# A change to a kernel

A Trainium2 kernel in raw Bass. Each change is traced through the code before it is run; then its result is given, and at the end why.

## The inputs

From the reference program:

~~~python
kernel_name = 'mk_adaln_d1_jaxref_r4_f33fa8'
_drawn_inputs = setup_inputs
def setup_inputs(seed: int=0):
    np.random.seed(seed)
    _w = jnp.asarray
    def _L0_attn_setup():
        import jax, jax.numpy as jnp
        import numpy as np
        B, T, C, H = (4, 1024, 512, 16)
        Dh = C // H
        def _feature_map(x):
            return jax.nn.elu(x) + 1.0
        key = jax.random.key(seed)
        ks = jax.random.split(key, 7)
        s = 0.02
        return {'x': jax.random.normal(ks[0], (B, T, C), dtype=jnp.float32), 'cos': jax.random.uniform(ks[1], (T, Dh), dtype=jnp.float32), 'sin': jax.random.uniform(ks[2], (T, Dh), dtype=jnp.float32), 'Wq': jax.random.normal(ks[3], (C, C), dtype=jnp.float32) * s, 'Wk': jax.random.normal(ks[4], (C, C), dtype=jnp.float32) * s, 'Wv': jax.random.normal(ks[5], (C, C), dtype=jnp.float32) * s, 'Wo': jax.random.normal(ks[6], (C, C), dtype=jnp.float32) * s}
    _L0_attn_in = _L0_attn_setup()
    def _L0_ffn_setup():
        import jax, jax.numpy as jnp
        import numpy as np
        IN_F, OUT_F = (512, 512)
        N_EXPERTS, RANK, TOP_K = (8, 128, 2)
        key = jax.random.key(seed)
        k_x, k_r, k_a, k_b = jax.random.split(key, 4)
        hidden_states = jax.random.normal(k_x, (4, 1024, IN_F), dtype=jnp.float32)
        router_w = jax.random.normal(k_r, (IN_F, N_EXPERTS), dtype=jnp.float32) * IN_F ** (-0.5)
        Wa = jax.random.normal(k_a, (N_EXPERTS, IN_F, RANK), dtype=jnp.float32) * IN_F ** (-0.5)
        Wb = jax.random.normal(k_b, (N_EXPERTS, RANK, OUT_F), dtype=jnp.float32) * RANK ** (-0.5)
        return {'hidden_states': hidden_states, 'router_w': router_w, 'Wa': Wa, 'Wb': Wb}
    _L0_ffn_in = _L0_ffn_setup()
    _L0_c = _w((lambda *s: np.random.randn(*s).astype(np.float32) * 0.05)(2, 512))
    _L0_wmod = _w((lambda *s: np.random.randn(*s).astype(np.float32) * 0.05)(512, 6 * 512) * 512 ** (-0.5))
    _d = {'L0_attn_x': _L0_attn_in['x'], 'L0_attn_cos': _L0_attn_in['cos'], 'L0_attn_sin': _L0_attn_in['sin'], 'L0_attn_Wq': _L0_attn_in['Wq'], 'L0_attn_Wk': _L0_attn_in['Wk'], 'L0_attn_Wv': _L0_attn_in['Wv'], 'L0_attn_Wo': _L0_attn_in['Wo'], 'L0_ffn_router_w': _L0_ffn_in['router_w'], 'L0_ffn_Wa': _L0_ffn_in['Wa'], 'L0_ffn_Wb': _L0_ffn_in['Wb'], 'L0_c': _L0_c, 'L0_wmod': _L0_wmod}
    _x0 = _d['L0_attn_x']
    _d['L0_attn_x'] = jax.random.normal(jax.random.fold_in(jax.random.key(seed), 1), (2, 1024, 512), dtype=_x0.dtype)
    del _x0
    return _d
def setup_inputs(seed=0):
    import zlib
    import numpy as np
    out = dict(_drawn_inputs(seed))
    spreads = {}
    factors = {'L0_attn_Wq': 8.0, 'L0_attn_Wk': 8.0, 'L0_attn_Wv': 6.904, 'L0_attn_Wo': 7.57}
    for name, (base, spread) in spreads.items():
        noise = np.random.default_rng([zlib.crc32(name.encode()), seed]).standard_normal(out[name].shape)
        drawn = base * np.exp(spread * noise) if base else spread * noise
        out[name] = jnp.asarray(drawn.astype(out[name].dtype))
    for name, factor in factors.items():
        out[name] = (out[name] * factor).astype(out[name].dtype)
    return out
~~~

## The kernel

This version passes the check below. Parts that the changes do not touch are left out, as marked.

~~~python
from contextlib import ExitStack
import concourse.bass as bass
from concourse import mybir
ALU = mybir.AluOpType
ACT = mybir.ActivationFunctionType
AX = mybir.AxisListType
F32 = mybir.dt.float32
F32R = mybir.dt.float32r
U32 = mybir.dt.uint32
P = 128
LN_EPS = 1e-5
DEN_EPS = 1e-6
NORM_FLOOR = 1e-12
GATE_FLOOR = 0.25
KB = 1024
CA, SA, SB, CB, GA, GB = range(6)
IN_WMOD = [1, 0, 3, 4, 2, 5]
Q, K, V = range(3)
def adaln_block(nc, x, c_cols, wq, wk, wv, wo, router, wa, wb, wmod, out):
    TOK, C = x.shape
    B = c_cols.shape[2]
    E, R, _ = wb.shape
    KC = C // P
    NT = TOK // P
    TB = NT // B
    DH = 32
    H = C // DH
    NB = E * R // C
    EPB = E // NB
    assert C == 512 and R == P and E == 8 and NT * P == TOK and TB * B == NT and TB == KC * NB == 8 and B == 2
    x_t = x.rearrange("(n p) c -> p n c", p=P)
    out_t = out.rearrange("(n p) c -> p n c", p=P)
    def chunked(w):
        return w.rearrange("(k p) n -> p k n", p=P)
    BASE = 16512
    ROW = C * 4
    WQKV_AT = BASE
    WO_AT = WQKV_AT + 2 * 3 * KC * ROW
    XQ_AT = WO_AT + KC * ROW
    U_AT = XQ_AT + NT * ROW
    WA_AT = U_AT + 2 * B * KC * ROW
    MODS_AT = WA_AT + 2 * KC * NB * ROW
    STAGE_AT = MODS_AT + 6 * B * ROW
    SMALL_AT = STAGE_AT + 13 * ROW
    def at(name, shape, dt, offset):
        return nc.alloc_sbuf_tensor_at(name, shape, dt, offset=offset)
    w_hi = at("w_hi", [P, 3, KC, C], F32R, WQKV_AT)
    w_lo = at("w_lo", [P, 3, KC, C], F32R, WQKV_AT + 3 * KC * ROW)
    wb_hi = at("wb_hi", [P, E, C], F32R, WQKV_AT)
    wb_lo = at("wb_lo", [P, E, C], F32R, WQKV_AT + E * ROW)
    wo_f = at("wo_f", [P, KC, C], F32, WO_AT)
    sT_hi = at("sT_hi", [P, E, P], F32R, WO_AT)
    sT_lo = at("sT_lo", [P, E, P], F32R, WO_AT + 2 * ROW)
    xq = at("xq", [P, NT, C], F32, XQ_AT)
    m_hi = at("m_hi", [P, B, KC, C], F32R, U_AT)
    m_lo = at("m_lo", [P, B, KC, C], F32R, U_AT + B * KC * ROW)
    wa_hi = at("wa_hi", [P, KC, E * R], F32R, WA_AT)
    wa_lo = at("wa_lo", [P, KC, E * R], F32R, WA_AT + KC * NB * ROW)
    wmod_raw = at("wmod_raw", [P, 6, KC, C], F32, U_AT)
    raw = at("w_raw", [P, 3, KC, C], F32, WQKV_AT + 3 * KC * ROW)
    wb_raw = at("wb_raw", [P, E, C], F32, WQKV_AT + E * ROW)
    wa_raw = at("wa_raw", [P, KC, E * R], F32, WA_AT + KC * NB * ROW)
    mods = at("mods", [P, 6, B, C], F32, MODS_AT)
    def stage(name, n, dt=F32, rows=1, shape=None):
        return at(name, shape or [P, rows * C], dt, STAGE_AT + n * ROW)
    h = stage("h", 0)
    hT_hi = stage("hT_hi", 1, F32R)
    hT_lo = stage("hT_lo", 2, F32R)
    exp_k, relu_k = stage("exp_k", 3), stage("relu_k", 4)
    exp_q, relu_q = stage("exp_q", 5), stage("relu_q", 6)
    k_sb, v_sb = stage("k_sb", 7), stage("v_sb", 8)
    k_acc = stage("k_acc", 9)
    kv_sb = stage("kv_sb", 10)
    mod_acc = [stage("mod_acc0", 11), stage("mod_acc1", 12)]
    gate_sign, gate_mag = mod_acc
    qzT_hi, qzT_lo = stage("qzT_hi", 3, F32R), stage("qzT_lo", 4, F32R)
    s_sb = stage("s_sb", 7, rows=NB)
    q_ksum = at("q_ksum", [P, C], F32, MODS_AT + (SA * B + 0) * ROW)
    qz = at("qz", [P, C], F32, MODS_AT + (SA * B + 1) * ROW)
    square = at("square", [P, C], F32, MODS_AT + (GA * B + 0) * ROW)
    ffn = at("ffn", [P, C], F32, MODS_AT + (GA * B + 1) * ROW)
    small_end = [SMALL_AT]
    def small(name, shape, dt=F32):
        n = 1
        for d in shape[1:]:
            n *= d
        t = at(name, shape, dt, small_end[0])
        small_end[0] += -(-n * 4 // 32) * 32
        return t
    ident = small("ident", [P, P])
    ones = small("ones", [P, P])
    head_mask = small("head_mask", [P, P])
    router_raw = small("router_raw", [P, KC, E])
    router_2 = small("router_2", [P, KC, 2 * E], F32R)
    c_sb = small("c_sb", [P, KC, B])
    exp_c = small("exp_c", [P, KC, B])
# ... lines 97 to 123 left out
    with ExitStack() as ctx:
        banks = [ctx.enter_context(nc.psum_tensor(f"bank{n}", [P, C], F32)) for n in range(8)]
# ... lines 126 to 131 left out
        def sem(name):
            return ctx.enter_context(nc.semaphore(name))
# ... lines 134 to 140 left out
        c_exp, silu_step, silu_ready = sem("c_exp"), sem("silu_step"), sem("silu_ready")
        mod_step, mod_acc_ready, mod_mm, mod_ready = (sem(s) for s in ("mod_step", "mod_acc_ready", "mod_mm", "mod_ready"))
        gate_step, gates_ready, wo_gated = sem("gate_step"), sem("gates_ready"), sem("wo_gated")
        w_hi_ready, w_lo_ready = sem("w_hi_ready"), sem("w_lo_ready")
        router_hi_ready, router_ready = sem("router_hi_ready"), sem("router_ready")
        wa_hi_ready, wa_ready = sem("wa_hi_ready"), sem("wa_ready")
        wb_hi_ready, wb_ready = sem("wb_hi_ready"), sem("wb_ready")
        bn_ready, stats_ready, var_ready, rstd_ready = (sem(s) for s in ("bn_ready", "stats_ready", "var_ready", "rstd_ready"))
        scaled_ready, h_ready = sem("scaled_ready"), sem("h_ready")
# ... lines 150 to 164 left out
        sp_passed, pool_passed, dve_passed, act_passed, pe_passed = (
            sem(s) for s in ("sp_passed", "pool_passed", "dve_passed", "act_passed", "pe_passed"))
        def wait(eng, s, value):
            if not (isinstance(value, int) and value <= 0):
                eng.wait_ge(s, value)
        def wait_apart(eng, passed, s, value):
            wait(eng, s, value)
            if not isinstance(value, int):
                eng.sem_inc(passed, 1)
        def cols(j, width=P):
            return slice(j * width, (j + 1) * width)
        def f32(t):
            return t.bitcast(F32)
        LOGITS = 2 * P
        CONSTANTS = 6 + P // DH + E
# ... lines 180 to 182 left out
        def _(sp):
            def load_wmod(n):
                j = IN_WMOD[n]
                return sp.dma_start(wmod_raw[:, n, :, :], chunked(wmod[:, cols(j, C)]))
            def load_wo(b):
                return sp.dma_start(wo_f[:], chunked(wo)).then_inc(wo_in, 16)
# ... lines 189 to 194 left out
            sp.dma_start(xq[:, 1:TB, :], x_t[:, 1:TB, :]).then_inc(x_in[1], 16)
            for n in (SB, CB, GA, GB):
                load_wmod(n).then_inc(wmod_in[2], 16)
            load_wo(0)
# ... lines 199 to 203 left out
            def reload_x(n):
                sp.wait_ge(qz_ready, n + 1)
                sp.dma_start(xq[:, n, :], x_t[:, n, :]).then_inc(x_again, 16)
                wait_apart(sp, sp_passed, x_again, 16 * (n + 1))
            def store(n):
                sp.wait_ge(out_ready, n + 1)
                sp.dma_start(out_t[:, n, :], xq[:, n, :]).then_inc(out_done, 16)
# ... lines 211 to 213 left out
            LAG = 4
            with sp.Fori(1, LAG) as n:
                reload_x(n)
            with sp.Fori(LAG, NT) as n:
                reload_x(n)
                store(n - LAG)
            with sp.Fori(NT - LAG, NT) as n:
                store(n)
            sp.wait_ge(out_done, 16 * NT)
        @block.gpsimd
        def _(pool):
            nc.gpsimd.memset(ident[:], 1.0).then_inc(const_step, 1)
            pool.wait_ge(const_step, 1)
            nc.gpsimd.affine_select(out=ident[:], in_=ident[:], compare_op=ALU.is_equal, fill=0.0, base=0,
                                    pattern=[[-1, P]], channel_multiplier=1).then_inc(ident_ready, 1)
            pool.wait_ge(ident_ready, 1)
            pool.wait_ge(const_ready, CONSTANTS)
            def inverse_std(m):
                pool.wait_ge(stats_ready, m + 1)
                wait_apart(pool, pool_passed, h_ready, m)
                nc.gpsimd.tensor_scalar(var_eps[:], mean_var[:, 1:2], LN_EPS, None, ALU.add).then_inc(var_ready, 1)
                pool.wait_ge(var_ready, m + 1)
                nc.gpsimd.tensor_tensor(rstd[:], var_eps[:], minus_half[:], ALU.pow).then_inc(rstd_ready, 1)
            inverse_std(0)
            def add_k(i, first):
                pool.wait_ge(k_ready, i + 1)
                if first:
                    wait(pool, ksum_mm, i // TB)
                    nc.gpsimd.tensor_copy(k_acc[:], k_sb[:]).then_inc(k_added, 1)
                else:
                    pool.wait_ge(k_added, i)
                    nc.gpsimd.tensor_tensor(k_acc[:], k_acc[:], k_sb[:], ALU.add).then_inc(k_added, 1)
            def split_wa(t):
                here = cols(t, C) if isinstance(t, int) else bass.ts(t, C)
                hi, lo, src = (w[:].rearrange("p k n -> p (k n)")[:, here] for w in (wa_hi, wa_lo, wa_raw))
                nc.gpsimd.tensor_copy(hi, src).then_inc(wa_hi_ready, 1)
                wait_apart(pool, pool_passed, wa_hi_ready, t + 1)
                nc.gpsimd.tensor_tensor(lo, src, f32(hi), ALU.subtract).then_inc(wa_ready, 1)
            def gate_wo(b):
                pool.wait_ge(wo_in, 16 * (b + 1))
                pool.wait_ge(gates_ready, 2)
                nc.gpsimd.tensor_tensor(wo_f[:], wo_f[:], mods[:, GA, b, :].unsqueeze(1).broadcast_to((P, KC, C)),
                                        ALU.mult).then_inc(wo_gated, 1)
            for b in range(B):
                i = b * TB
                inverse_std(i + 1)
                add_k(i, True)
                if b == 1:
                    pool.wait_ge(wa_in, 16)
                    pool.wait_ge(mod_acc_ready, 6 * B)
                    split_wa(0)
                with pool.Fori(1, TB - 1) as t:
                    inverse_std(b * TB + t + 1)
                    add_k(b * TB + t, False)
                    if b == 1:
                        split_wa(t)
                i = b * TB + TB - 1
                if i + 1 < NT:
                    inverse_std(i + 1)
                gate_wo(b)
                add_k(i, False)
                if b == 1:
                    split_wa(TB - 1)
            def inverse_norm(n):
                pool.wait_ge(sq_ready, n + 1)
                wait_apart(pool, pool_passed, logits_ready, n)
                nc.gpsimd.tensor_scalar(sq_floor[:], sq_sum[:], NORM_FLOOR * NORM_FLOOR, None, ALU.max).then_inc(sq_floored, 1)
                pool.wait_ge(sq_floored, n + 1)
                nc.gpsimd.tensor_tensor(inv_norm[:], sq_floor[:], minus_half[:], ALU.pow).then_inc(norm_ready, 1)
            def add_ffn(n):
                pool.wait_ge(ffn_ready, n + 1)
                nc.gpsimd.tensor_tensor(xq[:, n, :], xq[:, n, :], ffn[:], ALU.add).then_inc(out_ready, 1)
            def step(i, has_prev, has_next):
                if has_next:
                    inverse_std(NT + i + 1)
                    inverse_norm(i + 1)
                if has_prev:
                    add_ffn(i - 1)
            inverse_std(NT)
            inverse_norm(0)
            step(0, False, True)
            with pool.Fori(1, NT - 3) as i:
                step(i, True, True)
            for i in range(NT - 3, NT):
# ... lines 298 to 300 left out
        def _(act):
            act.wait_ge(c_in, 16)
            nc.scalar.activation(exp_c[:], c_sb[:], ACT.Exp, scale=-1.0).then_inc(c_exp, 1)
            def split_w(j):
                act.wait_ge(w_in[j], 16)
                nc.scalar.activation(w_hi[:, j, :, :], raw[:, j, :, :], ACT.Copy).then_inc(w_hi_ready, 1)
            def spread_mod(u, bank, n, b):
                wait_apart(act, act_passed, mod_mm, u + 1)
                nc.scalar.activation(mods[:, n, b, :], mod_ps[bank][:], ACT.Identity,
                                     bias=mod_bias[:, bass.ds(n, 1)]).then_inc(mod_ready, 1)
            def split_hT(m, last_read=None):
                act.wait_ge(h_transposed, m + 1)
                if last_read is not None:
                    act.wait_ge(*last_read)
                nc.scalar.activation(hT_hi[:], hT_ps[:], ACT.Copy).then_inc(hT_hi_ready, 1)
# ... lines 316 to 322 left out
            def phi_parts_k(i):
                act.wait_ge(k_mm, i + 1)
                wait(act, k_ready, i)
                nc.scalar.activation(exp_k[:], k_ps[:], ACT.Exp)
                nc.scalar.activation(relu_k[:], k_ps[:], ACT.Relu).then_inc(k_parts, 1)
            def copy_v(i):
                act.wait_ge(v_mm, i + 1)
                wait(act, kv_mm, i)
                nc.scalar.activation(v_sb[:], v_ps[:], ACT.Copy).then_inc(v_ready, 1)
            def phi_parts_q(i):
                act.wait_ge(q_mm, i + 1)
                wait(act, q_ready, i)
                nc.scalar.activation(exp_q[:], q_ps[:], ACT.Exp)
                nc.scalar.activation(relu_q[:], q_ps[:], ACT.Relu).then_inc(q_parts, 1)
            def tile(i, u=None, n=None):
                phi_parts_k(i)
                if u is not None:
                    for e in range(B):
                        spread_mod(u + e, e, *(n[e] if isinstance(n, list) else (n, e)))
                copy_v(i)
                split_hT(i + 1, (q_mm, i + 1))
                phi_parts_q(i)
            def sum_k_out(b):
                act.wait_ge(ksum_mm, b + 1)
                act.wait_ge(h_ready, (b + 1) * TB)
                nc.scalar.activation(mods[:, CA, b, :], ksum_ps[:], ACT.Copy).then_inc(ksum_ready, 1)
            def split_m(b):
                for j in range(KC):
                    act.wait_ge(m_mm, b * KC + j + 1)
                    nc.scalar.activation(m_hi[:, b, j, :], m_ps[b][j][:], ACT.Copy).then_inc(m_hi_ready, 1)
            tile(0)
            tile(1, 2, [(CA, 1), (SA, 1)])
            with act.Fori(2, 6) as t:
                tile(t, 2 * t, t)
            for i in (TB - 2, TB - 1):
                tile(i)
            sum_k_out(0)
            split_m(0)
            with act.Fori(TB, NT - 1) as i:
                tile(i)
            def split_qz(n):
                act.wait_ge(qz_transposed, n + 1)
                wait(act, attn_mm, n)
                nc.scalar.activation(qzT_hi[:], t_ps[:], ACT.Copy).then_inc(qzT_hi_ready, 1)
            def square_sum(n):
                act.wait_ge(h_ready, NT + n + 1)
                wait(act, norm_ready, n)
                nc.scalar.activation(square[:], h[:], ACT.Square, accum_out=sq_sum[:]).then_inc(sq_ready, 1)
            def step(i, has_next, has_second):
                act.wait_ge(logit_T_mm, i + 1)
                nc.scalar.activation(logits_T[:], logit_ps[0:2 * E, 0:P], ACT.Copy).then_inc(logits_T_ready, 1)
                act.wait_ge(top2_step, TOP2 * i + 4)
                nc.scalar.activation(ratio[:], gap[:], ACT.Exp).then_inc(ratio_ready, 1)
                if has_second:
                    split_qz(i + 2)
                if has_next:
                    square_sum(i + 1)
                    split_hT(NT + i + 1)
                act.wait_ge(s_transposed, i + 1)
                for j in range(NB):
                    last = nc.scalar.activation(sT_hi[:, j * EPB:(j + 1) * EPB, :], sT_ps[j][:], ACT.Copy)
                last.then_inc(sT_hi_ready, 1)
# ... lines 385 to 396 left out
            for g in range(2):
                e = slice(g * E // 2, (g + 1) * E // 2)
                nc.scalar.activation(wb_hi[:, e, :], wb_raw[:, e, :], ACT.Copy).then_inc(wb_hi_ready, 1)
            with act.Fori(1, NT - 3) as i:
                step(i, True, True)
            for i in range(NT - 3, NT):
                step(i, i + 1 < NT, i + 2 < NT)
        @block.vector
        def _(dve):
# ... lines 406 to 418 left out
            dve.wait_ge(c_exp, 1)
            nc.vector.tensor_scalar(exp_c[:], exp_c[:], 1.0, None, ALU.add).then_inc(silu_step, 1)
            dve.wait_ge(silu_step, 1)
            nc.vector.reciprocal(exp_c[:], exp_c[:]).then_inc(silu_step, 1)
            dve.wait_ge(silu_step, 2)
            nc.vector.tensor_tensor(silu_c[:], exp_c[:], c_sb[:], ALU.mult).then_inc(silu_ready, 1)
            dve.wait_ge(silu_ready, 1)
            def mod_sum(u, bank, n, b):
                acc = mod_acc[bank]
                wait(dve, mod_mm, u - 1)
                nc.vector.tensor_scalar(acc[:], wmod_raw[:, n, 0, :], silu_c[:, 0, b:b + 1], None,
                                        ALU.mult).then_inc(mod_step, 1)
                for k in range(1, KC):
                    dve.wait_ge(mod_step, (KC - 1) * u + k)
                    last = nc.vector.scalar_tensor_tensor(out=acc[:], in0=wmod_raw[:, n, k, :], scalar=silu_c[:, k, b:b + 1],
                                                          in1=acc[:], op0=ALU.mult, op1=ALU.add)
                    last.then_inc(mod_step if k < KC - 1 else mod_acc_ready, 1)
            def floor_gate(g, n, b):
                gate = mods[:, n, b, :]
                nc.vector.tensor_scalar(gate_sign[:], gate, 0.0, 2.0, ALU.is_ge, ALU.mult).then_inc(gate_step, 1)
                dve.wait_ge(gate_step, 3 * g + 1)
                nc.vector.tensor_scalar(gate_sign[:], gate_sign[:], -1.0, None, ALU.add).then_inc(gate_step, 1)
                dve.wait_ge(gate_step, 3 * g + 2)
                nc.vector.tensor_tensor(gate_mag[:], gate, gate_sign[:], ALU.mult).then_inc(gate_step, 1)
                dve.wait_ge(gate_step, 3 * g + 3)
                nc.vector.scalar_tensor_tensor(out=gate, in0=gate_mag[:], scalar=GATE_FLOOR, in1=gate_sign[:],
                                               op0=ALU.max, op1=ALU.mult).then_inc(gates_ready, 1)
                dve.wait_ge(gates_ready, g + 1)
            def statistics(m, src):
                nc.vector.bn_stats(out=bn6[:], in_=src).then_inc(bn_ready, 1)
                dve.wait_ge(bn_ready, m + 1)
                wait_apart(dve, dve_passed, rstd_ready, m)
                nc.vector.bn_aggr(out=mean_var[:], in_=bn6[:]).then_inc(stats_ready, 1)
                dve.wait_ge(stats_ready, m + 1)
            def modulate(m, src, scale, shift):
                wait(dve, h_transposed, m)
                nc.vector.scalar_tensor_tensor(out=h[:], in0=src, scalar=mean_var[:, 0:1], in1=scale,
                                               op0=ALU.subtract, op1=ALU.mult).then_inc(scaled_ready, 1)
                dve.wait_ge(scaled_ready, m + 1)
                dve.wait_ge(rstd_ready, m + 1)
                nc.vector.scalar_tensor_tensor(out=h[:], in0=h[:], scalar=rstd[:, 0:1], in1=shift,
                                               op0=ALU.mult, op1=ALU.add).then_inc(h_ready, 1)
            def rest_of_hT(m):
                dve.wait_ge(hT_hi_ready, m + 1)
                nc.vector.tensor_tensor(hT_lo[:], hT_ps[:], f32(hT_hi[:]), ALU.subtract).then_inc(hT_lo_ready, 1)
            def rest_of_w(j, n):
                dve.wait_ge(w_hi_ready, n + 1)
                nc.vector.tensor_tensor(w_lo[:, j, :, :], raw[:, j, :, :], f32(w_hi[:, j, :, :]),
                                        ALU.subtract).then_inc(w_lo_ready, 1)
# ... lines 468 to 470 left out
            dve.wait_ge(x_in[0], 16)
            statistics(0, xq[:, 0, :])
            dve.wait_ge(mod_ready, 2)
            modulate(0, xq[:, 0, :], mods[:, CA, 0, :], mods[:, SA, 0, :])
            rest_of_w(K, 0)
            rest_of_hT(0)
            rest_of_w(V, 1)
            rest_of_w(Q, 2)
            def next_norm(i, b):
                statistics(i, xq[:, i, :])
                modulate(i, xq[:, i, :], mods[:, CA, b, :], mods[:, SA, b, :])
            def phi_k(i):
                dve.wait_ge(k_parts, i + 1)
                wait(dve, k_added, i)
                wait(dve, kv_mm, i)
                nc.vector.scalar_tensor_tensor(out=k_sb[:], in0=exp_k[:], scalar=1.0, in1=relu_k[:],
                                               op0=ALU.min, op1=ALU.add).then_inc(k_ready, 1)
            def phi_q(i):
                dve.wait_ge(q_parts, i + 1)
                nc.vector.scalar_tensor_tensor(out=xq[:, i, :], in0=exp_q[:], scalar=1.0, in1=relu_q[:],
                                               op0=ALU.min, op1=ALU.add).then_inc(q_ready, 1)
            def tile(i, b, u=None, n=None):
                next_norm(i + 1, b)
                units = [] if u is None else [(u + e, e, *(n[e] if isinstance(n, list) else (n, e))) for e in range(B)]
                if units:
                    mod_sum(*units[0])
                phi_k(i)
                if units:
                    mod_sum(*units[1])
                rest_of_hT(i + 1)
                phi_q(i)
            def mask_kv(b):
                dve.wait_ge(kv_mm, (b + 1) * TB)
                wait(dve, m_mm, b * KC)
                nc.vector.tensor_tensor(kv_sb[:].rearrange("p (j e) -> p j e", e=P),
                                        kv_ps[:].rearrange("p (j e) -> p j e", e=P),
                                        head_mask[:].unsqueeze(1).broadcast_to((P, KC, P)),
                                        ALU.mult).then_inc(kv_ready, 1)
            def rest_of_m(b):
                for j in range(KC):
                    dve.wait_ge(m_hi_ready, b * KC + j + 1)
                    nc.vector.tensor_tensor(m_lo[:, b, j, :], m_ps[b][j][:], f32(m_hi[:, b, j, :]),
                                            ALU.subtract).then_inc(m_ready, 1)
            dve.wait_ge(x_in[1], 16)
            tile(0, 0, 2, [(CA, 1), (SA, 1)])
            dve.wait_ge(wmod_in[2], 16 * 4)
            with dve.Fori(1, 5) as t:
                tile(t, 0, 2 * t + 2, t + 1)
            with dve.Fori(5, TB - 1) as t:
                tile(t, 0)
                dve.wait_ge(mod_ready, 6 * B)
                for e in range(B):
                    floor_gate(B * (t - 5) + e, t - 5 + GA, e)
                dve.sem_inc(dve_passed, 1)
            dve.wait_ge(router_in, 16)
            nc.vector.tensor_copy(router_2[:, :, 0:E], router_raw[:]).then_inc(router_hi_ready, 1)
            dve.wait_ge(router_hi_ready, 1)
            nc.vector.tensor_tensor(router_2[:, :, E:2 * E], router_raw[:], f32(router_2[:, :, 0:E]),
                                    ALU.subtract).then_inc(router_ready, 1)
            dve.wait_ge(x_in[2], 16)
            tile(TB - 1, 1)
            mask_kv(0)
            rest_of_m(0)
            with dve.Fori(TB, NT - 1) as i:
                tile(i, 1)
            def normalise_q(n):
                ksum = mods[:, CA, n // TB, :]
                wait(dve, q_ksum_ready, n)
                nc.vector.tensor_tensor(q_ksum[:], xq[:, n, :], ksum, ALU.mult).then_inc(q_ksum_ready, 1)
                dve.wait_ge(q_ksum_ready, n + 1)
                nc.vector.tensor_reduce(den[:], q_ksum[:].rearrange("p (h d) -> p h d", d=DH), AX.X,
                                        ALU.add).then_inc(den_step, 1)
                dve.wait_ge(den_step, 3 * n + 1)
                nc.vector.tensor_scalar(den_eps[:], den[:], DEN_EPS, None, ALU.add).then_inc(den_step, 1)
                dve.wait_ge(den_step, 3 * n + 2)
                nc.vector.reciprocal(z[:], den_eps[:]).then_inc(den_step, 1)
                dve.wait_ge(den_step, 3 * n + 3)
                wait(dve, qz_transposed, n)
                nc.vector.tensor_tensor(qz[:].rearrange("p (h d) -> p h d", d=DH),
                                        xq[:, n, :].rearrange("p (h d) -> p h d", d=DH),
                                        z[:].unsqueeze(2).broadcast_to((P, H, DH)), ALU.mult).then_inc(qz_ready, 1)
            def rest_of_qz(n):
                dve.wait_ge(qzT_hi_ready, n + 1)
                nc.vector.tensor_tensor(qzT_lo[:], t_ps[:], f32(qzT_hi[:]), ALU.subtract).then_inc(qzT_lo_ready, 1)
            def add_attention(n):
                dve.wait_ge(attn_mm, n + 1)
                dve.wait_ge(x_again, 16 * (n + 1))
                nc.vector.tensor_tensor(xq[:, n, :], xq[:, n, :], attn_ps[:], ALU.add).then_inc(x1_ready, 1)
                wait_apart(dve, dve_passed, x1_ready, n + 1)
            def norm_2(n, between=None):
                b = n // TB
                statistics(NT + n, xq[:, n, :])
                if between is not None:
                    rest_of_qz(between)
                wait(dve, sq_ready, n)
                modulate(NT + n, xq[:, n, :], mods[:, CB, b, :], mods[:, SB, b, :])
            def top2(n):
                base = TOP2 * n
                dve.wait_ge(logit_mm, n + 1)
                dve.wait_ge(norm_ready, n + 1)
                nc.vector.tensor_scalar(logit_lo[:], logit_ps[:, LOGITS + E:LOGITS + 2 * E], inv_norm[:, 0:1], None,
                                        ALU.mult).then_inc(top2_step, 1)
                dve.wait_ge(top2_step, base + 1)
                nc.vector.scalar_tensor_tensor(out=logits[:], in0=logit_ps[:, LOGITS:LOGITS + E], scalar=inv_norm[:, 0:1],
                                               in1=logit_lo[:], op0=ALU.mult, op1=ALU.add).then_inc(logits_ready, 1)
                wait_apart(dve, dve_passed, logits_ready, n + 1)
                nc.vector.max(out=top[:], in_=logits[:]).then_inc(top2_step, 1)
                wait_apart(dve, dve_passed, top2_step, base + 2)
                nc.vector.max_index(top_at[:], top[:], logits[:]).then_inc(top2_step, 1)
                dve.wait_ge(top2_step, base + 3)
                nc.vector.tensor_tensor(gap[:], top[:, 1:2], top[:, 0:1], ALU.subtract).then_inc(top2_step, 1)
                nc.vector.tensor_copy(top_at_f[:], top_at[:, 0:2]).then_inc(top2_step, 1)
                dve.wait_ge(ratio_ready, n + 1)
                nc.vector.tensor_scalar(ratio_1[:], ratio[:], 1.0, None, ALU.add).then_inc(top2_step, 1)
                dve.wait_ge(top2_step, base + 6)
                nc.vector.reciprocal(weight[:, 0:1], ratio_1[:]).then_inc(top2_step, 1)
                dve.wait_ge(top2_step, base + 7)
                nc.vector.tensor_tensor(weight[:, 1:2], ratio[:], weight[:, 0:1], ALU.mult).then_inc(top2_step, 1)
                dve.wait_ge(top2_step, base + 8)
                nc.vector.tensor_scalar(combine_0[:], expert_no[:], top_at_f[:, 0:1], weight[:, 0:1],
                                        ALU.is_equal, ALU.mult)
                nc.vector.tensor_scalar(combine_1[:], expert_no[:], top_at_f[:, 1:2], weight[:, 1:2],
                                        ALU.is_equal, ALU.mult).then_inc(top2_step, 1)
                dve.wait_ge(top2_step, base + 9)
                nc.vector.tensor_tensor(combine[:], combine_0[:], combine_1[:], ALU.add).then_inc(top2_step, 1)
                dve.wait_ge(top2_step, base + 10)
            def scale_up(n):
                dve.wait_ge(up_mm, n + 1)
                wait(dve, s_transposed, n)
                for j in range(NB):
                    last = nc.vector.tensor_tensor(
                        s_sb[:, cols(j, C)].rearrange("p (e r) -> p e r", r=R),
                        up_ps[j][:].rearrange("p (e r) -> p e r", r=R),
                        combine[:, j * EPB:(j + 1) * EPB].unsqueeze(2).broadcast_to((P, EPB, R)), ALU.mult)
                last.then_inc(s_ready, 1)
            def rest_of_s(n):
                dve.wait_ge(sT_hi_ready, n + 1)
                for j in range(NB):
                    last = nc.vector.tensor_tensor(sT_lo[:, j * EPB:(j + 1) * EPB, :],
                                                   sT_ps[j][:].rearrange("p (e t) -> p e t", t=P),
                                                   f32(sT_hi[:, j * EPB:(j + 1) * EPB, :]), ALU.subtract)
                last.then_inc(sT_lo_ready, 1)
            def gate_ffn(n):
                dve.wait_ge(ffn_mm, n + 1)
                wait(dve, out_ready, n)
                nc.vector.tensor_tensor(ffn[:], ffn_ps[:], mods[:, GB, n // TB, :], ALU.mult).then_inc(ffn_ready, 1)
            def step(i, has_prev, has_next, has_second, has_third):
                top2(i)
                scale_up(i)
                if has_next:
                    add_attention(i + 1)
                if has_next:
                    norm_2(i + 1, i + 2 if has_second else None)
                if has_prev:
                    gate_ffn(i - 1)
                if has_third:
                    normalise_q(i + 3)
                if has_next:
                    rest_of_hT(NT + i + 1)
                rest_of_s(i)
            dve.wait_ge(ksum_ready, 1)
            normalise_q(0)
            phi_k(NT - 1)
            rest_of_qz(0)
            phi_q(NT - 1)
            mask_kv(1)
            normalise_q(1)
            add_attention(0)
            norm_2(0, 1)
            rest_of_m(1)
            normalise_q(2)
            rest_of_hT(NT)
            step(0, False, True, True, True)
            for g in range(2):
                e = slice(g * E // 2, (g + 1) * E // 2)
                dve.wait_ge(wb_hi_ready, g + 1)
                nc.vector.tensor_tensor(wb_lo[:, e, :], wb_raw[:, e, :], f32(wb_hi[:, e, :]),
                                        ALU.subtract).then_inc(wb_ready, 1)
            dve.wait_ge(ksum_ready, B)
            step(1, True, True, True, True)
            with dve.Fori(2, NT - 3) as i:
                step(i, True, True, True, True)
            for i in range(NT - 3, NT):
# ... lines 654 to 656 left out
        def _(pe):
            mm = nc.tensor.matmul
            def sum_mod(u, bank):
                pe.wait_ge(mod_acc_ready, u + 1)
                wait(pe, mod_ready, u - 1)
                mm(mod_ps[bank][:], ones[:], mod_acc[bank][:], start=True, stop=True).then_inc(mod_mm, 1)
            def transpose_h(m):
                pe.wait_ge(h_ready, m + 1)
                for k in range(KC):
                    last = nc.tensor.transpose(hT_ps[:, cols(k)], h[:, cols(k)], ident[:])
                last.then_inc(h_transposed, 1)
            def project(dst, hi, lo, w_hi_of, w_lo_of, hi_ready=None, lo_ready=None):
                for k in range(KC):
                    mm(dst, hi[:, cols(k)], w_hi_of(k), start=(k == 0), stop=False)
                    mm(dst, hi[:, cols(k)], w_lo_of(k), start=False, stop=False)
                if lo_ready is not None:
                    pe.wait_ge(*lo_ready)
                for k in range(KC):
                    last = mm(dst, lo[:, cols(k)], w_hi_of(k), start=False, stop=(k == KC - 1))
                return last
            def project_h(j, dst, lo_ready=None):
                return project(dst[:], hT_hi, hT_lo, lambda k: w_hi[:, j, k, :], lambda k: w_lo[:, j, k, :], lo_ready=lo_ready)
            pe.wait_ge(const_ready, CONSTANTS)
# ... lines 680 to 683 left out
            def times_k(i):
                pe.wait_ge(hT_hi_ready, i + 1)
                wait(pe, k_parts, i)
                if isinstance(i, int) and i == 0:
                    pe.wait_ge(w_lo_ready, 1)
                project_h(K, k_ps, (hT_lo_ready, i + 1)).then_inc(k_mm, 1)
            def times_v(i):
                wait(pe, v_ready, i)
                if isinstance(i, int) and i == 0:
                    pe.wait_ge(w_lo_ready, 2)
                project_h(V, v_ps).then_inc(v_mm, 1)
            def times_q(i):
                wait(pe, q_parts, i)
                if isinstance(i, int) and i == 0:
                    pe.wait_ge(w_lo_ready, 3)
                project_h(Q, q_ps).then_inc(q_mm, 1)
            def add_kv(i, t):
                pe.wait_ge(k_ready, i + 1)
                pe.wait_ge(v_ready, i + 1)
                if t == 0:
                    wait(pe, kv_ready, i // TB)
                    wait(pe, m_ready, i // TB * KC)
                for j in range(KC):
                    last = mm(kv_ps[:, cols(j)], v_sb[:, cols(j)], k_sb[:, cols(j)],
                              start=(t == 0 and j == 0), stop=(t == TB - 1), skip_group_check=True)
                last.then_inc(kv_mm, 1)
            def tile(i, t=None, u=None):
                times_k(i)
                if u is not None:
                    for e in range(B):
                        sum_mod(u + e, e)
                times_v(i)
                transpose_h(i + 1)
                if isinstance(i, int) and i == TB:
                    pe.wait_ge(m_ready, KC)
                times_q(i)
                add_kv(i, t)
            def sum_k(b):
                pe.wait_ge(k_added, (b + 1) * TB)
                wait(pe, ksum_ready, b)
                mm(ksum_ps[:], ones[:], k_acc[:], start=True, stop=True).then_inc(ksum_mm, 1)
            def make_m(b):
                pe.wait_ge(wo_gated, b + 1)
                pe.wait_ge(q_parts, (b + 1) * TB)
                pe.wait_ge(v_ready, (b + 1) * TB)
                pe.wait_ge(kv_ready, b + 1)
                wait(pe, m_ready, b * KC)
                for j in range(KC):
                    mm(m_ps[b][j][:], kv_sb[:, cols(j)], wo_f[:, j, :], start=True, stop=True).then_inc(m_mm, 1)
            tile(0, 0)
            tile(1, 1, 2)
            with pe.Fori(2, 6) as t:
                tile(t, None, 2 * t)
            tile(TB - 2)
            tile(TB - 1, TB - 1)
            sum_k(0)
            make_m(0)
            tile(TB, 0)
            with pe.Fori(TB + 1, NT - 1) as i:
                tile(i)
            def transpose_qz(n, bank_read):
                pe.wait_ge(qz_ready, n + 1)
                if bank_read is not None:
                    pe.wait_ge(*bank_read)
                for k in range(KC):
                    last = nc.tensor.transpose(t_ps[:, cols(k)], qz[:, cols(k)], ident[:])
                last.then_inc(qz_transposed, 1)
            def attention(n):
                b = n // TB
                pe.wait_ge(qzT_hi_ready, n + 1)
                wait(pe, x1_ready, n)
                project(attn_ps[:], qzT_hi, qzT_lo, lambda k: m_hi[:, b, k, :], lambda k: m_lo[:, b, k, :],
                        lo_ready=(qzT_lo_ready, n + 1)).then_inc(attn_mm, 1)
            def experts_up(i):
# ... lines 758 to 760 left out
                for k in range(KC):
                    for j in range(NB):
                        mm(up_ps[j][:], hT_hi[:, cols(k)], wa_hi[:, k, cols(j, C)], start=(k == 0), stop=False)
                        mm(up_ps[j][:], hT_hi[:, cols(k)], wa_lo[:, k, cols(j, C)], start=False, stop=False)
                pe.wait_ge(hT_lo_ready, NT + i + 1)
                for k in range(KC):
                    for part in (hT_hi, hT_lo):
                        last = mm(logit_ps[0:2 * E, 0:P], router_2[:, k, :], part[:, cols(k)],
                                  start=(k == 0 and part is hT_hi), stop=(k == KC - 1 and part is hT_lo))
                last.then_inc(logit_T_mm, 1)
                for k in range(KC):
                    for j in range(NB):
                        last = mm(up_ps[j][:], hT_lo[:, cols(k)], wa_hi[:, k, cols(j, C)], start=False, stop=(k == KC - 1))
                last.then_inc(up_mm, 1)
                wait_apart(pe, pe_passed, logits_T_ready, i + 1)
                nc.tensor.transpose(logit_ps[:, LOGITS:LOGITS + 2 * E], logits_T[:], ident[0:2 * E, 0:2 * E]).then_inc(logit_mm, 1)
            def experts_down(n):
                pe.wait_ge(sT_hi_ready, n + 1)
                wait(pe, ffn_ready, n)
                for e in range(E):
                    mm(ffn_ps[:], sT_hi[:, e, :], wb_hi[:, e, :], start=(e == 0), stop=False)
                    mm(ffn_ps[:], sT_hi[:, e, :], wb_lo[:, e, :], start=False, stop=False)
                pe.wait_ge(sT_lo_ready, n + 1)
                for e in range(E):
                    last = mm(ffn_ps[:], sT_lo[:, e, :], wb_hi[:, e, :], start=False, stop=(e == E - 1))
                last.then_inc(ffn_mm, 1)
            def transpose_s(i):
                pe.wait_ge(s_ready, i + 1)
                wait(pe, sT_lo_ready, i)
                for e in range(E):
                    last = nc.tensor.transpose(sT_ps[e // EPB][:, cols(e % EPB)], s_sb[:, cols(e)], ident[:])
                last.then_inc(s_transposed, 1)
            def step(i, has_prev, has_next, has_second):
                experts_up(i)
                if has_second:
                    transpose_qz(i + 2, (hT_lo_ready, NT + i + 1))
                if has_next:
                    attention(i + 1)
                if has_prev:
                    experts_down(i - 1)
                if has_next:
                    if has_second:
                        pe.wait_ge(qzT_lo_ready, i + 3)
                    transpose_h(NT + i + 1)
                transpose_s(i)
            times_k(NT - 1)
            times_v(NT - 1)
            transpose_qz(0, (hT_lo_ready, NT))
            times_q(NT - 1)
            add_kv(NT - 1, TB - 1)
            sum_k(1)
            pe.wait_ge(m_ready, KC)
            pe.wait_ge(q_parts, NT)
            attention(0)
            transpose_qz(1, (qzT_lo_ready, 1))
            make_m(1)
            pe.wait_ge(qzT_lo_ready, 2)
            transpose_h(NT)
            pe.wait_ge(router_ready, 1)
            pe.wait_ge(wa_ready, TB)
            pe.wait_ge(m_ready, B * KC)
            step(0, False, True, True)
            pe.wait_ge(wb_ready, 2)
            step(1, True, True, True)
            with pe.Fori(2, NT - 3) as i:
                step(i, True, True, True)
            for i in range(NT - 3, NT):
                step(i, True, i + 1 < NT, i + 2 < NT)
            experts_down(NT - 1)
def kernel(L0_attn_x, L0_attn_cos, L0_attn_sin, L0_attn_Wq, L0_attn_Wk, L0_attn_Wv, L0_attn_Wo,
           L0_ffn_router_w, L0_ffn_Wa, L0_ffn_Wb, L0_c, L0_wmod):
    import concourse.bacc as bacc
    import numpy as np
    from concourse.bass_utils import run_bass_kernel_spmd
    def dense(a):
        return np.ascontiguousarray(a)
    x = np.asarray(L0_attn_x)
    c = np.asarray(L0_c)
    experts, features, rank = L0_ffn_Wa.shape
    chunks = features // P
    arrays = {
        "x": dense(x.reshape(-1, features)),
        "c_cols": dense(c.T.reshape(chunks, P, -1).transpose(1, 0, 2)),
        "wq": dense(np.asarray(L0_attn_Wq).T),
# ... lines 845 to 851 left out
    }
    nc = bacc.Bacc("TRN2", target_bir_lowering=False, num_devices=1)
    args = [nc.dram_tensor(name, a.shape, mybir.dt.from_np(a.dtype), kind="ExternalInput").ap()
            for name, a in arrays.items()]
    out = nc.dram_tensor("out", arrays["x"].shape, F32, kind="ExternalOutput").ap()
# ... lines 857 to 860 left out
~~~

## The check

Each version is built for the chip and then run in the instruction-level simulator with its race detector on. The run must end, and the outputs must be finite and agree with the reference within bounds. A version can fail by a data race, a semaphore race, a deadlock, NaN or inf, wrong values, a read of memory that it has not written, or a refusal by the build. The simulator fills memory that was never written with NaN and refuses most reads of bytes that still belong to an earlier tile.

## Change 1, to the kernel above

~~~diff
--- before.py
+++ after.py
@@ -72,7 +72,7 @@
     k_acc = stage("k_acc", 9)
     kv_sb = stage("kv_sb", 10)
     mod_acc = [stage("mod_acc0", 11), stage("mod_acc1", 12)]
-    gate_sign, gate_mag = mod_acc
+    gate_sign = at("gate_sign", [P, C], F32, STAGE_AT + 10 * ROW)
     qzT_hi, qzT_lo = stage("qzT_hi", 3, F32R), stage("qzT_lo", 4, F32R)
     s_sb = stage("s_sb", 7, rows=NB)
     q_ksum = at("q_ksum", [P, C], F32, MODS_AT + (SA * B + 0) * ROW)
@@ -262,18 +262,20 @@
                     pool.wait_ge(wa_in, 16)
                     pool.wait_ge(mod_acc_ready, 6 * B)
                     split_wa(0)
-                with pool.Fori(1, TB - 1) as t:
+                with pool.Fori(1, TB - 2) as t:
                     inverse_std(b * TB + t + 1)
                     add_k(b * TB + t, False)
                     if b == 1:
                         split_wa(t)
-                i = b * TB + TB - 1
-                if i + 1 < NT:
-                    inverse_std(i + 1)
-                gate_wo(b)
-                add_k(i, False)
-                if b == 1:
-                    split_wa(TB - 1)
+                for t in (TB - 2, TB - 1):
+                    i = b * TB + t
+                    if i + 1 < NT:
+                        inverse_std(i + 1)
+                    if t == TB - 2:
+                        gate_wo(b)
+                    add_k(i, False)
+                    if b == 1:
+                        split_wa(t)
             def inverse_norm(n):
                 pool.wait_ge(sq_ready, n + 1)
                 wait_apart(pool, pool_passed, logits_ready, n)
@@ -439,9 +441,9 @@
                 dve.wait_ge(gate_step, 3 * g + 1)
                 nc.vector.tensor_scalar(gate_sign[:], gate_sign[:], -1.0, None, ALU.add).then_inc(gate_step, 1)
                 dve.wait_ge(gate_step, 3 * g + 2)
-                nc.vector.tensor_tensor(gate_mag[:], gate, gate_sign[:], ALU.mult).then_inc(gate_step, 1)
+                nc.vector.tensor_tensor(gate, gate, gate_sign[:], ALU.mult).then_inc(gate_step, 1)
                 dve.wait_ge(gate_step, 3 * g + 3)
-                nc.vector.scalar_tensor_tensor(out=gate, in0=gate_mag[:], scalar=GATE_FLOOR, in1=gate_sign[:],
+                nc.vector.scalar_tensor_tensor(out=gate, in0=gate, scalar=GATE_FLOOR, in1=gate_sign[:],
                                                op0=ALU.max, op1=ALU.mult).then_inc(gates_ready, 1)
                 dve.wait_ge(gates_ready, g + 1)
             def statistics(m, src):
@@ -489,14 +491,19 @@
                 dve.wait_ge(q_parts, i + 1)
                 nc.vector.scalar_tensor_tensor(out=xq[:, i, :], in0=exp_q[:], scalar=1.0, in1=relu_q[:],
                                                op0=ALU.min, op1=ALU.add).then_inc(q_ready, 1)
-            def tile(i, b, u=None, n=None):
+            def tile(i, b, u=None, n=None, gates=None):
                 next_norm(i + 1, b)
                 units = [] if u is None else [(u + e, e, *(n[e] if isinstance(n, list) else (n, e))) for e in range(B)]
                 if units:
                     mod_sum(*units[0])
+                if gates is not None:
+                    dve.wait_ge(mod_ready, B * (gates + GA + 1))
+                    floor_gate(B * gates, gates + GA, 0)
                 phi_k(i)
                 if units:
                     mod_sum(*units[1])
+                if gates is not None:
+                    floor_gate(B * gates + 1, gates + GA, 1)
                 rest_of_hT(i + 1)
                 phi_q(i)
             def mask_kv(b):
@@ -516,12 +523,8 @@
             dve.wait_ge(wmod_in[2], 16 * 4)
             with dve.Fori(1, 5) as t:
                 tile(t, 0, 2 * t + 2, t + 1)
-            with dve.Fori(5, TB - 1) as t:
-                tile(t, 0)
-                dve.wait_ge(mod_ready, 6 * B)
-                for e in range(B):
-                    floor_gate(B * (t - 5) + e, t - 5 + GA, e)
-                dve.sem_inc(dve_passed, 1)
+            for g in range(2):
+                tile(TB - 3 + g, 0, gates=g)
             dve.wait_ge(router_in, 16)
             nc.vector.tensor_copy(router_2[:, :, 0:E], router_raw[:]).then_inc(router_hi_ready, 1)
             dve.wait_ge(router_hi_ready, 1)
@@ -616,11 +619,10 @@
                 nc.vector.tensor_tensor(ffn[:], ffn_ps[:], mods[:, GB, n // TB, :], ALU.mult).then_inc(ffn_ready, 1)
             def step(i, has_prev, has_next, has_second, has_third):
                 top2(i)
-                scale_up(i)
                 if has_next:
                     add_attention(i + 1)
-                if has_next:
                     norm_2(i + 1, i + 2 if has_second else None)
+                scale_up(i)
                 if has_prev:
                     gate_ffn(i - 1)
                 if has_third:
@@ -797,6 +799,8 @@
                 if has_next:
                     attention(i + 1)
                 if has_prev:
+                    if isinstance(i, int) and i == 1:
+                        pe.wait_ge(wb_ready, 2)
                     experts_down(i - 1)
                 if has_next:
                     if has_second:
@@ -820,7 +824,6 @@
             pe.wait_ge(wa_ready, TB)
             pe.wait_ge(m_ready, B * KC)
             step(0, False, True, True)
-            pe.wait_ge(wb_ready, 2)
             step(1, True, True, True)
             with pe.Fori(2, NT - 3) as i:
                 step(i, True, True, True)
~~~

### Trace

1. The hunks.
 a. `gate_sign` moves from stage slot 11 to slot 10 (the bytes of `kv_sb`); `gate_mag` disappears.
 b. Pool: the `Fori` shrinks to t = 1..5; t = 6, 7 become static, and `gate_wo(b)` moves before `add_k` of t = 6.
 c. `floor_gate`: op 3 writes `gate` in place, op 4 reads `gate`.
 d. DVE `tile` gains `gates`, with a wait on `mod_ready` and two `floor_gate` calls.
 e. The `Fori(5, TB - 1)` becomes two static tiles; one `dve_passed` increment goes.
 f. DVE `step`: `scale_up` moves behind `add_attention` and `norm_2`.
 g. PE: the wait on `wb_ready` moves from before `step(1)` to inside it, before `experts_down(0)`.

2. Hunk a. Does anybody own slot 10 when `gate_sign` is written? Among the printed lines only `kv_sb` lies there. Its first writer is `mask_kv(0)`, on DVE after tile(7, 1), and PE reads it in `make_m` only after `kv_ready`. The last gate ends with `dve.wait_ge(gates_ready, g + 1)`, g = 3, so op 4's read of `gate_sign` is complete before `mask_kv(0)` issues. Size [P, C] fp32 is one ROW, the same as `kv_sb`. The printed code holds no further use of `gate_mag`; lines 97-123 are left out.

3. Hunk c. Op 1 writes sign from `gate`, and `gate_step` 3g+1 is awaited; op 2 adjusts it, 3g+2 awaited; op 3 makes gate*sign = |gate| in place, 3g+3 awaited; op 4 gives max(|gate|, 0.25)*sign. The Trainium skill's Vector engine page says DRAIN does not make a same-engine read-after-write safe; each pair here has its semaphore wait. Op 3 overwrites `gate` after op 1's read has completed (3g+1). Overlap is exact and elementwise, fp32 with two SBUF tensor inputs, so no 2-port mode splits it. All start at partition 0. Values equal the former ones.

4. Hunk d, the count of `mod_ready`. Units: 0, 1 before the loops (`modulate(0)` waits for 2), 2, 3 in tile(0), then for t = 1..4 u = 2t+2: 4, 5 are n = 2; 6, 7 n = 3; 8, 9 n = 4 (GA); 10, 11 n = 5 (GB). gates = 0 waits for B*(0+4+1) = 10, which covers units 8 and 9; gates = 1 waits for 12. Both b are covered by one wait. ACT spreads u = 2t, n = t for t = 2..5, the same order. `gate_step` and `gates_ready` go g = 0, 1 in tile 5 and 2, 3 in tile 6, contiguous with the waits.

5. Can DVE stall for ever on those waits? At tile 5 it needs `mod_ready` 10: ACT tile 4 after `phi_parts_k(4)`, PE `sum_mod(8)`, `sum_mod(9)` in tile 4, fed by accumulators from DVE tile 3. At tile 6 it needs 12: ACT tile 5 spreads units 10, 11 after `k_ready` 5 and `k_mm` 6; PE tile 5 needs `mod_acc_ready` 12 from DVE tile 4. Nothing there waits for `phi_k(5)` or `phi_k(6)`, which now come later. While g = 0, 1 work on GA, ACT may write GB: other bytes. The former alias with `mod_acc`, which PE reads for unit 11, is gone, so the earlier start does not touch it.

6. Hunk e: waits that left with the block are replaced by step 4's; `dve_passed` has no printed waiter. Static tiles 5 and 6 run `next_norm(6)` and `next_norm(7)` with b = 0, then the printed tile(7, 1) follows. No tile is skipped or doubled: 0, 1..4, 5, 6, 7.

7. Hunk b, trips. t = 0 static, 1..5 loop, 6 and 7 static. For b = 0: `inverse_std` m = 7 and 8; `add_k` i = 6, 7. For b = 1: i = 14 runs `inverse_std(15)`, i = 15 skips it since 16 < 16 is false. `split_wa` covers 0, 1..5, 6, 7, eight slices of 512 = 4096 columns, and `wa_hi_ready` t+1 counts in order.

8. Does the earlier `gate_wo(0)` close a cycle? It follows `inverse_std(7)`, whose `stats_ready` 8 comes from DVE tile 6; `gates_ready` 2 came in tile 5. `wo_in` 16 comes from a load SP issues early. `phi_k(6)` needs `k_added` 6, already made by `add_k(5)`; `phi_k(7)` needs 7, made right after `gate_wo(0)`. No cycle. `gate_wo(1)` at i = 14 needs `wo_in` 32; the second load's waits are in left-out SP lines. The natural guard, completion of `make_m(0)`'s reads, happens on PE between tiles 7 and 8, well before i = 14. The data read, GA for each b, is final at `gates_ready` 2. `square` and `ffn`, which reuse GA bytes, are written only in the second phase, whereas `wo_gated` 2 leads through `make_m(1)` and `m_ready` 8 to step 0; `square` lies in GA b = 0, read on Pool only by `gate_wo(0)`, long finished.

9. Hunk f, deadlock. DVE step i: `top2(i)`, then `add_attention(i+1)` needs `attn_mm` i+2. PE reaches `attention(i+1)` after `experts_up(i)` and `transpose_qz(i+2, ...)`, needing `qz_ready` i+3 (DVE step i-1), `hT_lo_ready` NT+i+1 (step i-1), `x1_ready` i+1: none wants `s_ready` i+1. `rest_of_qz(i+2)` needs ACT `split_qz`, which waits for `attn_mm` i+2. `modulate` needs Pool's `rstd_ready`, `sq_ready` i+1 and `h_transposed` NT+i+1, all from step i-1 or independent. `experts_down(i-1)` needs `sT_lo_ready` i, end of step i-1. `transpose_s(i)`, the only printed waiter on `s_ready` i+1, is PE's last call in the step, and ACT waits for `s_transposed` only after `split_hT(NT+i+1)`. At i = 0, a middle 7 and 14 this holds; at 15 `has_next` is false and the order is the old one.

10. Hunk f, memory. `up_ps` is now read later. Can PE write those banks first? `experts_up(i+1)` follows `transpose_s(i)`, which waits for `s_ready` i+1. The bank map is left out, but names point to eight: hT/t shared (the `hT_lo_ready` and `qzT_lo_ready` guards show it), attn, up x2, logit, ffn, sT x2. `transpose_h` was formerly behind `scale_up` through `h_ready`, and that order is lost; yet the bank it writes is the one `transpose_qz(i+2)` already filled without waiting for `s_ready`, so it cannot be an `up_ps` bank. `combine` is overwritten only in `top2(i+1)`, behind `logit_mm` i+2, which follows `s_ready` i+1. `s_sb` (slots 7, 8) meets nothing `norm_2` touches (`h`, slot 0; `qzT`, slots 3, 4). `logit_ps` is read in `top2`, before `s_ready` still.

11. Hunk g. The readers of `wb_hi` and `wb_lo` on PE are the matmuls of `experts_down`; the first call is `experts_down(0)` in step(1), an int i, so the wait is emitted directly before it. `experts_up(1)`, `transpose_qz(3)` and `attention(2)` read wa, qz and m bytes. DVE makes `wb_ready` 2 before its own step 1, so no cycle arises. The three `experts_up` lines left out cannot be judged, but the `up_ps` reads of step 0 are carried by `s_ready` 1 as above.

12. Weighing: no fault was met. The riskiest new access is the late `up_ps` read in `scale_up`, closed by `pe.wait_ge(s_ready, i + 1)` in `transpose_s`; next is `gate_sign` over `kv_sb`, closed by `dve.wait_ge(gates_ready, g + 1)`. Remaining doubt lies in left-out SP lines and the bank map. The forecast is a pass.

Verdict before the run: it passes the check (chance of passing: 88 in 100).

### Result

The version passed the check.

## Why change 1 passed

A near version failed with a data race:

~~~text
RaceCondition: Single-core race (core 0)
WRITE(mod_acc0_77) without proper synchronization with prior op READ(mod_acc0_77) which is PE instruction #247, but this WRITE is only synchronized with PE instructions through #230.
Prior Instruction I-1709 :  PE Matmult wait:S[mod_ready]>=R[PE_tmp_1706] out=[dt.float32@bank6_set:[[512, 128], [1, 512]]] in=[dt.float32@mod_acc0_77_set:[[512, 128], [1, 512]], dt.float32@ones_87_set:[[128, 128], [1, 128]]] start_tensor_calc=True stop_tensor_calc=True tile_size=(128, 128) tile_position=(0, 0)  update:S[mod_mm]++1
[cut]
~~~

From that version to this one:

~~~diff
--- before.py
+++ after.py
@@ -73,5 +73,5 @@
     kv_sb = stage("kv_sb", 10)
     mod_acc = [stage("mod_acc0", 11), stage("mod_acc1", 12)]
-    gate_sign, gate_mag = mod_acc
+    gate_sign = at("gate_sign", [P, C], F32, STAGE_AT + 10 * ROW)
     qzT_hi, qzT_lo = stage("qzT_hi", 3, F32R), stage("qzT_lo", 4, F32R)
     s_sb = stage("s_sb", 7, rows=NB)
@@ -263,16 +263,18 @@
                     pool.wait_ge(mod_acc_ready, 6 * B)
                     split_wa(0)
-                with pool.Fori(1, TB - 1) as t:
+                with pool.Fori(1, TB - 2) as t:
                     inverse_std(b * TB + t + 1)
                     add_k(b * TB + t, False)
                     if b == 1:
                         split_wa(t)
-                i = b * TB + TB - 1
-                if i + 1 < NT:
-                    inverse_std(i + 1)
-                gate_wo(b)
-                add_k(i, False)
-                if b == 1:
-                    split_wa(TB - 1)
+                for t in (TB - 2, TB - 1):
+                    i = b * TB + t
+                    if i + 1 < NT:
+                        inverse_std(i + 1)
+                    if t == TB - 2:
+                        gate_wo(b)
+                    add_k(i, False)
+                    if b == 1:
+                        split_wa(t)
             def inverse_norm(n):
                 pool.wait_ge(sq_ready, n + 1)
@@ -440,7 +442,7 @@
                 nc.vector.tensor_scalar(gate_sign[:], gate_sign[:], -1.0, None, ALU.add).then_inc(gate_step, 1)
                 dve.wait_ge(gate_step, 3 * g + 2)
-                nc.vector.tensor_tensor(gate_mag[:], gate, gate_sign[:], ALU.mult).then_inc(gate_step, 1)
+                nc.vector.tensor_tensor(gate, gate, gate_sign[:], ALU.mult).then_inc(gate_step, 1)
                 dve.wait_ge(gate_step, 3 * g + 3)
-                nc.vector.scalar_tensor_tensor(out=gate, in0=gate_mag[:], scalar=GATE_FLOOR, in1=gate_sign[:],
+                nc.vector.scalar_tensor_tensor(out=gate, in0=gate, scalar=GATE_FLOOR, in1=gate_sign[:],
                                                op0=ALU.max, op1=ALU.mult).then_inc(gates_ready, 1)
                 dve.wait_ge(gates_ready, g + 1)
~~~

The riskiest place is the earlier `floor_gate`. At tile 5 DVE now waits only for `B * (gates + GA + 1)` = 10, so units 8 and 9 are spread, while PE may still run `sum_mod(10, 0)` and `sum_mod(11, 1)`, which read `mod_acc[0]` and `mod_acc[1]`.

`gate_sign = at("gate_sign", [P, C], F32, STAGE_AT + 10 * ROW)` keeps the gate scratch off those bytes, and the in-place `gate` product removes the second scratch. Slot 10 is `kv_sb`, first written by `mask_kv(0)`, after the last `dve.wait_ge(gates_ready, g + 1)`.

The near version kept `gate_sign, gate_mag = mod_acc`. Its message reports a write to `mod_acc0_77` not ordered after a PE read whose `mod_ready` wait value sits in a register. The reader is likely unit 10's matmul and the writer likely the first op of `floor_gate(0)`; the message names only the reader's form. `gate_mag` over `mod_acc1` was open to unit 11 likewise (not run as a separate case).

In the kernel before change 1, `dve.wait_ge(mod_ready, 6 * B)` = 12 came before every gate and covered both reads. The deciding rule, that a write must be ordered after an earlier read on another engine, comes from the message; the counts come from the code.

On a chip. No chip run of this version is shown, and a pass in the simulator leaves that open.

The trace in hindsight. The forecast was right. Steps 2, 4 and 5 decided it: slot 10 is free until `mask_kv(0)`, the wait of 10 covers GA, and the `mod_acc` alias is gone. Step 5 is incomplete in "which PE reads for unit 11", since it names only one of the open reads: with the wait at 10, units 10 and 11 are both open; `mod_acc0`, the old `gate_sign`, is read by unit 10, and unit 11 reads `mod_acc1`, the old `gate_mag`. Step 12 ranked the late `up_ps` read as riskiest, whereas the near run failed on the gate scratch.

Step 10's bank map and step 8's second `wo_in` load rested on left-out lines; the pass settles both for the simulator only.

To carry over. When a wait is lowered so that work starts earlier, list every buffer that work writes as scratch and check whether the increments no longer awaited were also guarding another engine's reads of those bytes.
